# A change to a kernel

A Trainium2 kernel in raw Bass. Each change is traced through the code before it is run; then its result is given, and at the end why.

## The inputs

From the reference program:

~~~python
kernel_name = 'mk_early_fusion_embed_d1_tok_img768_r4_cdc8c9'
~~~

The reference program's inputs, by name, type and shape:

~~~text
x: float32 [64, 3, 96, 96]
x_txt: int32 [64, 32]
L0_tok_W: float32 [192, 768]
L0_tok_b: float32 [192]
L0_tok_pos: float32 [1, 36, 192]
L0_txt_tok_embed: float32 [50257, 768]
L0_txt_W1: float32 [192, 768]
L0_txt_b1: float32 [192]
L0_txt_W2: float32 [192, 192]
L0_txt_b2: float32 [192]
L0_attn_w_qkv: float32 [576, 192]
L0_attn_b_qkv: float32 [576]
L0_attn_w_proj: float32 [192, 192]
L0_attn_b_proj: float32 [192]
L0_ffn_w_fc_sh: float32 [192, 192]
L0_ffn_w_proj_sh: float32 [192, 192]
L0_ffn_w1: float32 [8, 192, 192]
L0_ffn_w2: float32 [8, 192, 192]
L0_ffn_router_w: float32 [8, 192]
L0_ffn_balance_bias: float32 [8]
~~~

## The kernel

This version passes the check below. Parts that the changes do not touch are left out, as marked.

~~~python
from contextlib import ExitStack
import concourse.bass as bass
from concourse import mybir
F32 = mybir.dt.float32
F16 = mybir.dt.float16
BF16 = mybir.dt.bfloat16
I16 = mybir.dt.int16
I32 = mybir.dt.int32
ALU = mybir.AluOpType
ACT = mybir.ActivationFunctionType
X = mybir.AxisListType.X
XY = mybir.AxisListType.XY
RMAX = bass.bass_isa.ReduceOp.max
P = 128
B = 64
C = 192
C1 = C - P
# ... lines 18 to 21 left out
N = NI + NT
T = B * N
TT = T // P
H = 12
HD = C // H
MW = 6356
PAIRS = H // 2
NQ = 64
# ... lines 30 to 36 stand in the diff
UC = (U + P - 1) // P
HB = 7
WEIGHED = E * C // P
W2M = UC - 1
# ... lines 41 to 45 left out
H16 = 1024.0
C0 = 0.35815147
def pipeline(eng, stages, groups):
    last = max(lag for _, lag in stages)
    lead = last + 2 + (groups - last) % 2
    def step(s):
        for fn, lag in stages:
            if 0 <= s - lag < groups:
                fn(s - lag, (s - lag) % 2, (s - lag) // 2)
    for s in range(lead):
        step(s)
    with eng.Fori(0, (groups - lead) // 2) as i:
        for p in (0, 1):
            for fn, lag in stages:
                g = lead + p - lag
                fn(i * 2 + g, g % 2, i + g // 2)
    for s in range(groups, groups + last):
        step(s)
def program(nc, x, x_txt, tok_W, tok_b, tok_pos, embed, W1, b1, W2, b2, w_qkv, b_qkv, w_proj, b_proj,
            w_fc_sh, w_proj_sh, w1, w2, router_w, balance_bias, ident_c, headmask_c, select_c, lower_c, out):
    ctx = ExitStack()
    with ctx:
# ... lines 68 to 70 left out
        def sem(name):
            if name not in sems:
                sems[name] = ctx.enter_context(nc.semaphore(name))
            return sems[name]
        def wait(eng, name, value):
            if isinstance(value, int) and value <= 0:
                return
            eng.wait_ge(sem(name), value)
# ... lines 79 to 94 left out
        ps = ctx.enter_context(nc.psum_tensor("ps", [P, 8, 512], F32))
        used = [0]
        def misc(words, dt=F32, rows=P):
            a = used[0]
            used[0] += words
            assert used[0] <= MW, used[0]
            v = M[0:rows, a:a + words]
            return v if dt == F32 else v.bitcast(dt)
        ident = sb("ident", [P, P])
        ident_b = sb("ident_b", [P, P], BF16)
# ... lines 105 to 117 left out
        idx = R1[:, 4928:4944].bitcast(I32)
# ... lines 119 to 124 left out
        WROWS = [([(0, P, 0)], 0), ([(C, P, 0)], P), ([(P, C1, 0), (C + P, C1, C1)], 2 * P),
                 ([(2 * C, 96, 0)], 2 * C), ([(2 * C + 96, 96, 0)], 2 * C + 96),
                 ([(3 * C, 96, 0)], 0), ([(3 * C + 96, 96, 0)], 96)]
        WJ = [(parts[-1][1] + parts[-1][2], at) for parts, at in WROWS]
        wq_rows = R2[:, 2700:2700 + 7 * 2 * P].rearrange("p (j c) -> p j c", j=7)
        wqT0 = misc(3 * C // 2, F16)
        wqT1 = misc(3 * C // 2, F16)
        wpb0 = misc(C // 2, BF16)
        wpb1 = misc(C // 2, BF16, rows=C1)
        wscale = misc(8)
        wtmp = R2[:, 4500:4500 + 7 * C].rearrange("p (j c) -> p j c", j=7)
        vrow = misc(C)
        prow = misc(C)
        bprow = misc(C)
        bvrow = misc(C)
# ... lines 140 to 143 left out
        xT = R2[:, 14336:14336 + 3 * 272].bitcast(F16).rearrange("p (a k t) -> p a k t", a=2, k=3)
# ... lines 145 to 147 left out
        extr = misc(4 * 16).rearrange("p (m k g) -> p m k g", m=2, k=2)
        QK0 = R2[:, 0:B * QKW // 2].bitcast(BF16).rearrange("p (b w) -> p b w", b=B)
        QK1 = R2[:, B * QKW // 2:B * QKW].bitcast(BF16).rearrange("p (b w) -> p b w", b=B)
        VQ = R0[0:N, 0:B * C // 2].bitcast(BF16).rearrange("p (b c) -> p b c", b=B)
# ... lines 152 to 164 stand in the diff
            a = w0[0]
            w0[0] += words
            assert w0[0] <= 4 * T
            v = R0[:, a:a + words]
            return v if dt == F32 else v.bitcast(dt)
        w1_ = [2 * T]
        def r1(words, dt=F32):
            a = w1_[0]
            w1_[0] += words
            assert w1_[0] <= B * C
            v = R1[:, a:a + words]
# ... lines 176 to 195 stand in the diff
                return r, k, 4 * r + k
            return r, b, 8 + 3 * (r - 2) + b
        PARTS = [(0, 4, 0), (2, 3, 8)]
# ... lines 199 to 207 stand in the diff
        xn2 = R1[:, 0:TT * 2 * P].rearrange("p (i c) -> p i c", i=TT)
        CT = R1[0:32, 8704:8704 + T // 2].bitcast(BF16)
        hr = R1[:, 0:7 * 256].rearrange("p (a t) -> p a t", a=HB)
        hc = R1[:, 1792:1792 + 7 * 256].rearrange("p (a t) -> p a t", a=HB)
        hs = R1[:, 3584:3584 + 7 * 256].rearrange("p (a t) -> p a t", a=HB)
        hh = [R1[:, 5376 + 896 * k:5376 + 896 * (k + 1)].bitcast(F16).rearrange("p (a t) -> p a t", a=HB) for k in range(2)]
# ... lines 214 to 217 left out
        w1s = [R2[:, U * k:U * (k + 1)].bitcast(F16) for k in range(2)]
        w2s = [R2[:, 2 * U + 1344 * k:2 * U + 1344 * (k + 1)].bitcast(F16).rearrange("p (m c) -> p m c", m=UC) for k in range(2)]
        XS = R2[:, 6144:6144 + 3 * T // 2].bitcast(F16).rearrange("p (k t) -> p k t", k=3)
# ... lines 221 to 224 left out
        rws = [R2[:, 15056 + 8 * k:15064 + 8 * k].bitcast(F16).rearrange("p (k e) -> p k e", k=2) for k in range(2)]
        rw_rows = R2[0:E, 15072:15072 + C + C1]
# ... lines 227 to 232 left out
        xs = R0[:, 0:768].bitcast(F16).rearrange("p (a k t) -> p a k t", a=2, k=3)
        cts = R0[0:32, 1024:1280].bitcast(BF16).rearrange("p (a t) -> p a t", a=2)
        C3 = misc(TT * 16, BF16).rearrange("p (i e) -> p i e", i=TT)
        csum = misc(2 * TT).rearrange("p (k i) -> p k i", k=2)
        turns = []
        def turn(pieces, rows, cols, dst):
            turns.append((pieces, rows, cols, dst))
# ... lines 240 to 245 left out
        for j, (m, at) in enumerate(WJ):
            d0, d1, end = (wqT0, wqT1, 2 * P) if j < 5 else (wpb0, wpb1, C)
            turn([(wq_rows[0:m, j, 0:P], m, 0)], P, m, d0[:, at:at + m])
# ... lines 249 to 280 left out
        def s1(k, rows=P):
            return sc[0:rows, k:k + 1]
        @block.sync
        def _(sp):
            sp.dma_start(ident[:, :], ident_c).then_inc(sem("consts"), 16)
# ... lines 286 to 314 left out
            def store_text(t, par, half):
                sp.wait_ge(sem("h_added"), t + 1)
                sp.dma_start(hv[bass.ds(t * 4, 4), NI:N, :], tstage[:, par, :]).then_inc(sem(f"t_stored{par}"), 16)
            pipeline(sp, [(store_text, 0)], 16)
# ... lines 319 to 335 left out
            def load_seqs(par, b, n):
                sp.dma_start(st0[:, par, 0:n], QK0[:, b, :]).then_inc(sem(f"st_qk{par}"), 16)
                sp.dma_start(st1[:, par, 0:n, 0:3 * NQ], QK1[0:C1, b, 0:3 * NQ]).then_inc(sem(f"st_qk{par}"), 16)
                sp.dma_start(st1[:, par, 0:n, 3 * NQ:QKW], QK1[C1:P, b, 3 * NQ:QKW]).then_inc(sem(f"st_qk{par}"), 16)
            def load_four(g, par, half):
# ... lines 341 to 344 left out
                load_seqs(par, bass.ds(g * 4, 4), 4)
            def load_two(g, par, half):
                wait(sp, "scored", 32 + g - 1)
# ... lines 348 to 354 stand in the diff
                src = w1[e] if e < E else w_fc_sh
                sp.dma_start(w1a[:, e * C:(e + 1) * C], src[0:P, :]).then_inc(sem("ffn_w"), 16)
                for k in range(2):
                    sp.dma_start(w1a[C1 * k:C1 * (k + 1), U + e * C:U + (e + 1) * C], src[P:C, :]).then_inc(sem("ffn_w"), 16)
            sp.dma_start(w2a[:, 0:UC - 2, :], w2.rearrange("e h c -> (e h) c").rearrange("(m p) c -> p m c", p=P)).then_inc(sem("ffn_w"), 16)
            sp.dma_start(w2a[:, UC - 2, :], w_proj_sh[0:P, :]).then_inc(sem("ffn_w"), 16)
            sp.dma_start(w2a[0:C1, UC - 1, :], w_proj_sh[P:C, :]).then_inc(sem("ffn_w"), 16)
# ... lines 362 to 369 left out
            def store(g, par, half):
                sp.wait_ge(sem("out_ready"), g + 1)
                sp.dma_start(ov[:, bass.ds(g * 2, 2), :], ost[:, par]).then_inc(sem(f"stored{par}"), 16)
            def load_x(g, par, half):
                wait(sp, "h_used", (g - 1) * UC)
                t = bass.ds(g * 256, 256)
                sp.dma_start(xs[:, par], XS[:, :, t]).then_inc(sem(f"xs{par}"), 16)
                sp.dma_start(cts[:, par], CT[:, t]).then_inc(sem(f"xs{par}"), 16)
            pipeline(sp, [(load_x, 0), (store, 2)], TT // 2)
# ... lines 379 to 381 left out
        def _(pool):
# ... lines 383 to 385 left out
            for t in range(16):
                if t >= 2:
                    pool.wait_ge(sem("pat_psum"), t - 1)
                pool.indirect_dma_start(emb[:, t % 2, :], None, embed,
                                        bass.IndirectOffsetOnAxis(ap=idx[:, t:t + 1], axis=0)).then_inc(sem(f"emb{t % 2}"), 16)
# ... lines 391 to 394 left out
            def normalise(g, par, half):
                pool.wait_ge(sem("ln_done"), 1 if isinstance(g, int) and g < 4 else 2)
                wait(pool, "x_psum", g - 1)
                b4 = bass.ds(g * 4, 4)
                v = xn[:, par, :, 0:C]
                pool.tensor_tensor(v, hb[:, b4, :], mv[:, b4, 0:1].to_broadcast([N, 4, C]), ALU.subtract).then_inc(sem("centred"), 1)
                pool.wait_ge(sem("centred"), g + 1)
                pool.tensor_tensor(v, v, rs[:, 2, b4].unsqueeze(2).to_broadcast([N, 4, C]), ALU.mult).then_inc(sem("xn"), 1)
            def v_bias(g, par, half):
                pool.wait_ge(sem("v_scaled"), g * 2 + 2)
                v = yv[:, bass.ds(g * 4, 4), :]
                pool.tensor_tensor(v, v, bvrow[0:N, :].unsqueeze(1).to_broadcast([N, 4, C]), ALU.add).then_inc(sem("v_stored"), 1)
            pipeline(pool, [(normalise, 0), (v_bias, 2)], 16)
            reduce_pair(Q_MX, "q_minmax")
            barrier(pool, "pool")
            def leftovers(c, par, half):
                pool.wait_ge(sem("q_rounded"), c + 1)
                for k, (_, _, QK, rows, _) in enumerate(QKPARTS):
                    if k == 1:
                        wait(pool, "scored", 4 * c - 2)
                    last = pool.tensor_tensor(QK[rows, bass.ds(c * 8, 8), 2 * NQ:3 * NQ].rearrange("p b (h i) -> p b h i", i=NL),
                                              qt[rows, par, k, :, 2 * NQ:2 * NQ + NL].unsqueeze(2).to_broadcast([rows.stop, 8, 16, NL]),
                                              headmask[rows, k, :].unsqueeze(1).unsqueeze(3).to_broadcast([rows.stop, 8, 16, NL]),
                                              ALU.mult)
                last.then_inc(sem("qk_chunk"), 1)
# ... lines 420 to 440 stand in the diff
            pool.partition_all_reduce(sc[:, G2:G4 + 1], sc[:, W_M1:W_M3 + 1], P, RMAX).then_inc(sem("w_reduced"), 1)
            for i in range(TT // 2):
                pool.wait_ge(sem("y2_a"), i + 1)
                y = y2[:, 2 * i:2 * i + 2, :]
                pool.tensor_tensor(y, y, bprow.unsqueeze(1).to_broadcast([P, 2, C]), ALU.add).then_inc(sem("y2"), 1)
            pool.wait_ge(sem("y2_minmax"), 1)
            pool.partition_all_reduce(sc[:, G0:G0 + 2], sc[:, Y_MX:Y_MX + 2], P, RMAX).then_inc(sem("reduced"), 1)
            def low_part(dst, ws, high, n):
                pool.wait_ge(sem("w_high"), n)
                pool.tensor_tensor(dst, ws, high, ALU.subtract).then_inc(sem("w_low"), 1)
            low_part(w1s[1], w1a, w1s[0], 1)
            low_part(w2s[1][:, 0:W2M, :], w2a[:, 0:W2M, :], w2s[0][:, 0:W2M, :], 2)
            low_part(w2s[1][0:C1, W2M, :], w2a[0:C1, W2M, :], w2s[0][0:C1, W2M, :], 3)
# ... lines 454 to 466 left out
        def _(act):
            def copy(out_, in_):
                return act.activation(out_, in_, ACT.Copy)
            def ident_(out_, in_, scale=1.0, bias=0.0):
                return act.activation(out_, in_, ACT.Identity, scale=scale, bias=bias)
            act.wait_ge(sem("consts"), 48)
            copy(ident_b[:, :], ident[:, :]).then_inc(sem("ident_b"), 1)
            for n in range(EMBED_TURNS):
                _, rows, cols, dst = turns[n]
                act.wait_ge(sem("w_psum"), n + 1)
                copy(dst, ps[0:rows, n % 2, 0:cols]).then_inc(sem("w_turned"), 1)
            def turned_text(t, par, half):
                act.wait_ge(sem("pat_psum"), t + 1)
                wait(act, "z_psum", t - 1)
                copy(patT[:, par, 0:384], ps[:, 2 * par, 0:384]).then_inc(sem("patT_a"), 1)
# ... lines 482 to 496 left out
            for q in range(4):
                if q < 3:
                    by_patch(q + 1, 0)
                for wp in range(GRID):
# ... lines 501 to 503 left out
                    copy(patT[:, n % 2, 0:288], ps[:, 2 * (n % 2), 0:288]).then_inc(sem("patT_a"), 1)
# ... lines 505 to 507 left out
            def twice(g, par, half):
                act.wait_ge(sem("xn"), g + 1)
                copy(xn[:, par, :, C:2 * P], xn[:, par, :, P:C]).then_inc(sem("xn_twice"), 1)
            def x_high(g, par, half):
                act.wait_ge(sem("x_psum"), g + 1)
                wait(act, "v_psum", (g - 1) * 2)
                act.activation(xT[:, par, 0:3:2, :], ps[:, 0:2, 0:272], ACT.Copy, scale=X_UNIT).then_inc(sem("x_high"), 1)
            def evac_qk(g, par, half):
                act.wait_ge(sem("qk_psum"), g + 1)
                cols = bass.ds(g * 272, 272)
                for j in range(3):
                    last = ident_(yqk[:, j, cols], ps[:, 2 + j, 0:272], scale=wscale[:, j:j + 1], bias=biases[:, 2 + j:3 + j])
# ... lines 520 to 524 left out
            pipeline(act, [(twice, 0), (x_high, 0), (evac_qk, 1), (more_roots, 0)], 16)
            barrier(act, "act")
            def to_halves(c, par, half):
                wait(act, "qk_chunk", c - 1)
                b8 = bass.ds(c * 8, 8)
                for k, (q, kk, _, rows, krows) in enumerate(QKPARTS):
                    t = qt[:, par, k]
                    for dst, src, r, scale in ((t[rows, :, 0:NQ], q[rows, b8, 0:NQ], rows, Q_EV),
                                               (t[rows, :, NQ:2 * NQ], q[rows, b8, 0:NQ], rows, Q_OD),
                                               (t[rows, :, 2 * NQ:2 * NQ + NL], q[rows, b8, NQ:N], rows, Q_INV),
                                               (t[krows, :, 2 * NQ + NL:QTW], kk[krows, b8, :], krows, Q_INV)):
                        last = ident_(dst, src, scale=sc[r, scale:scale + 1], bias=sc[r, T2:T2 + 1])
                last.then_inc(sem("q_added"), 1)
            pipeline(act, [(to_halves, 0)], 8)
            act.wait_ge(sem("qk_chunk"), 8)
            for n in range(2):
                bs = slice(32 * n, 32 * n + 32)
# ... lines 542 to 571 stand in the diff
            ident_(oT[1], oT[1], scale=s1(O_SC, C1), bias=s1(T2, C1)).then_inc(sem("o_added"), 1)
            act.wait_ge(sem("w_unit"), 1)
            act.wait_ge(sem("ffn_w"), 16 * 33)
            for ws, high, s_ in ((w1a, w1s[0], W_S1), (w2a[:, 0:W2M, :], w2s[0][:, 0:W2M, :], W_S2),
                                 (w2a[0:C1, W2M, :], w2s[0][0:C1, W2M, :], W_S2)):
                chain(act, "scalar_step", ident_(ws, ws, scale=s1(s_, ws.shape[0])))
                copy(high, ws).then_inc(sem("w_high"), 1)
# ... lines 579 to 581 left out
            copy(xn2[:, :, C:2 * P], xn2[:, :, P:C])
            barrier(act, "act")
            act.wait_ge(sem("rw_psum"), 1)
            chain(act, "scalar_step", ident_(rwT, ps[:, 5, 0:2 * E].rearrange("p (k e) -> p k e", k=2), scale=s1(W_S3)))
            copy(rws[0], rwT).then_inc(sem("rw_high"), 1)
            for i in range(TT // 2):
                act.wait_ge(sem("x2_psum"), i + 1)
                src = ps[:, i % 2, :].rearrange("p (k i t) -> p k i t", k=2, i=2)
                act.activation(XS[:, 0:3:2, 2 * P * i:2 * P * (i + 1)].rearrange("p k (i t) -> p k i t", i=2), src,
                               ACT.Copy, scale=X_UNIT).then_inc(sem("X_high"), 1)
            act.wait_ge(sem("routed"), TT // 2)
            act.activation(scr[0], ps[:, 2, 0:TT * E].rearrange("p (i e) -> p i e", e=E), ACT.Sigmoid, scale=s1(W_RU)).then_inc(sem("sigmoid"), 1)
            act.wait_ge(sem("ffn_c"), 32)
            copy(sel_b, sel_w).then_inc(sem("sel_b"), 1)
            for q in range(5):
                act.wait_ge(sem("ct_psum"), q + 1)
                n = min(8, TT - 8 * q) * P
                copy(CT[:, 1024 * q:1024 * q + n], ps[0:32, 3 + q % 2, 0:n // 2].bitcast(BF16)).then_inc(sem("CT"), 1)
            barrier(act, "act")
            def relu(g, m, par, n, half):
# ... lines 602 to 604 left out
                act.activation(hr[0:rows, m % HB, :], ps[0:rows, m % 2, 0:256], ACT.Relu, scale=H_UNIT).then_inc(sem("relu"), 1)
            def high(g, m, par, n, half):
# ... lines 607 to 609 left out
                copy(hh[0][0:rows, m % HB, :], hs[0:rows, m % HB, :]).then_inc(sem("high"), 1)
            chunks([(relu, 0), (high, 3)])(act)
        @block.vector
        def _(dve):
            def ch(ins):
                chain(dve, "vector_step", ins)
# ... lines 616 to 663 left out
            for n in range(EMBED_TURNS, len(turns)):
                _, rows, cols, dst = turns[n]
                dve.wait_ge(sem("w_psum"), n + 1)
                dve.tensor_copy(dst, ps[0:rows, n % 2, 0:cols]).then_inc(sem("w_turned"), 1)
# ... lines 668 to 715 left out
            def x_low(g, par, half):
                dve.wait_ge(sem("x_high"), g + 1)
                dve.scalar_tensor_tensor(xT[:, par, 1, :], ps[:, 0, 0:272], X_UNIT, xT[:, par, 0, :], ALU.mult, ALU.subtract)
                dve.scalar_tensor_tensor(xT[C1:P, par, 2, :], ps[C1:P, 1, 0:272], X_UNIT, xT[C1:P, par, 2, :],
                                         ALU.mult, ALU.subtract).then_inc(sem("xT"), 1)
            def scale_v(g, par, half):
                for k in range(2):
                    dve.wait_ge(sem("v_psum"), g * 2 + k + 1)
                    tt(yv[:, bass.ds(g * 4 + 2 * k, 2), :], ps[0:N, 5 + k, 0:2 * C].rearrange("p (b c) -> p b c", b=2),
                       vrow[0:N, :].unsqueeze(1).to_broadcast([N, 2, C]), ALU.mult).then_inc(sem("v_scaled"), 1)
            def extremes_qkv(g, par, half):
# ... lines 727 to 729 left out
                at = bass.ds(g, 1)
# ... lines 731 to 733 left out
                dve.tensor_reduce(extr[0:N, 1, 1, at], v, XY, ALU.min).then_inc(sem("qkv_extremes"), 1)
# ... lines 735 to 782 left out
            ts(VQ, vt, s1(Q_CAPM, N), H16 + 512.0, ALU.min, ALU.subtract)
            dve.wait_ge(sem("extremes"), 32)
            ch(dve.tensor_reduce(s1(A_MX), rowmax, XY, ALU.max))
# ... lines 786 to 791 left out
            ch(ts(s1(A_K1), s1(A_K1), HD ** -0.5, None, ALU.mult))
            ch(ts(sc[:, A_MX:A_MX + 2], sc[:, G0:G0 + 2], s1(A_K1), None, ALU.mult))
            scale_of(A_MX, A_NMN, A_S, A_INV, A_CAP)
            ch(ts(s1(A_CAP), s1(A_CAP), H16 + 512.0, None, ALU.add))
            ch(dve.memset(s1(A_M16), H16 + 512.0))
            ch(tt(s1(A_KK), s1(A_K1), s1(A_INV), ALU.mult))
            ch(ts(s1(A_NKK), s1(A_KK), -1.0, None, ALU.mult))
            ch(dve.reciprocal(s1(A_IS), s1(A_S)))
            def floor_(k, tmp):
                ch(ts(s1(tmp), s1(k), MAGIC, MAGIC, ALU.add, ALU.subtract))
                ch(tt(s1(T1), s1(tmp), s1(k), ALU.is_gt))
                ch(tt(s1(tmp), s1(tmp), s1(T1), ALU.subtract))
                ch(ts(s1(T1), s1(k), 4194304.0, None, ALU.is_gt))
                ch(tt(s1(T0), s1(k), s1(tmp), ALU.subtract))
# ... lines 806 to 808 left out
            ch(ts(s1(A_B), s1(A_A), MAGIC, MAGIC, ALU.add, ALU.subtract))
# ... lines 810 to 812 left out
            ch(dve.reciprocal(s1(A_IA), s1(A_A)))
            ch(ts(s1(A_NA), s1(A_A), -1.0, None, ALU.mult))
# ... lines 815 to 819 left out
            ch(ts(s1(A_BH), s1(A_A), H16, -H16, ALU.mult, ALU.add))
            ch(ts(s1(T0), s1(A_B), 0.5, None, ALU.mult))
            ch(tt(s1(A_BH), s1(A_BH), s1(T0), ALU.subtract))
            ch(tt(s1(T0), s1(T0), s1(T0), ALU.mult))
# ... lines 824 to 830 stand in the diff
            ch(ts(rmq, rmq, s1(A_CAP), None, ALU.min))
# ... lines 832 to 887 stand in the diff
            dve.wait_ge(sem("reduced"), 3)
            ch(ts(sc[:, O_MX:O_MX + 2], sc[:, G0:G0 + 2], s1(Q_S), None, ALU.mult))
            scale_of(O_MX, O_NMN, O_S, O_INV, O_CAPM)
# ... lines 891 to 900 left out
            ch(dve.tensor_reduce(s1(T0, C1), w2a[0:C1, W2M, :], X, ALU.max, apply_absolute_value=True))
            ch(tt(s1(W_M2, C1), s1(W_M2, C1), s1(T0, C1), ALU.max))
            dve.drain().then_inc(sem("w_max"), 1)
            dve.wait_ge(sem("o_added"), 2)
            ts(oq[0], oT[0], s1(O_CAPM), MAGIC, ALU.min, ALU.subtract)
            ts(oq[1], oT[1], s1(O_CAPM, C1), MAGIC, ALU.min, ALU.subtract).then_inc(sem("oq"), 1)
            for i in range(TT // 2):
                dve.wait_ge(sem("y2_psum"), i + 1)
                tt(y2[:, 2 * i:2 * i + 2, :], ps[:, i % 4, 0:2 * C].rearrange("p (j c) -> p j c", j=2),
                   prow.unsqueeze(1).to_broadcast([P, 2, C]), ALU.mult).then_inc(sem("y2_a"), 1)
            dve.wait_ge(sem("w_reduced"), 1)
            ch(ts(sc[:, W_E1:W_E3 + 1], sc[:, G2:G4 + 1], 2.0 ** -25, None, ALU.max))
            ch(ts(sc[:, W_E1:W_E3 + 1].bitcast(I32), sc[:, W_E1:W_E3 + 1].bitcast(I32), 0x7F800000, None, ALU.bitwise_and))
# ... lines 914 to 943 left out
            tt(rws[1], rwT, rws[0], ALU.subtract).then_inc(sem("rw_low"), 1)
            for i in range(TT // 2):
# ... lines 946 to 949 left out
                dve.scalar_tensor_tensor(XS[C1:P, 2, t], src[C1:P, 1], X_UNIT, XS[C1:P, 2, t], ALU.mult, ALU.subtract).then_inc(sem("X"), 1)
# ... lines 951 to 986 left out
            def low(g, m, par, n, half):
# ... lines 988 to 990 left out
                tt(hh[1][0:rows, m % HB, :], hs[0:rows, m % HB, :], hh[0][0:rows, m % HB, :], ALU.subtract).then_inc(sem("low"), 1)
# ... lines 992 to 1000 left out
        def _(pe):
            def mm(o, a, b, start=True, stop=True):
                return pe.matmul(o, a, b, start=start, stop=stop, skip_group_check=True)
            pe.wait_ge(sem("consts"), 48)
            pe.wait_ge(sem("w_rows"), 48)
            def turn_weights(first, end):
                for n in range(first, end):
                    pieces, rows, cols, dst = turns[n]
# ... lines 1009 to 1050 left out
            for q in range(4):
                pe.wait_ge(sem("by_patch_a"), q + 1)
                pe.wait_ge(sem("by_patch_b"), q + 1)
                for wp in range(GRID):
# ... lines 1055 to 1057 left out
                    for k in range(KC):
                        c, half = k // 2, k % 2
                        src = xp[:, q % 2, c, (2 * wp + half) * P:(2 * wp + half + 1) * P]
                        last = pe.transpose(ps[:, 2 * (n % 2) + k // 3, (k % 3) * 96:(k % 3) * 96 + 96], src, ident[0:96, 0:96])
# ... lines 1062 to 1066 left out
            def turn_x(g, par, half):
                pe.wait_ge(sem("xn_twice"), g + 1)
                wait(pe, "xT", g)
                for k in range(4):
                    pe.transpose(ps[:, 0, k * N:(k + 1) * N], xn[:, par, k, 0:P], ident[0:N, 0:N])
                    last = pe.transpose(ps[:, 1, k * N:(k + 1) * N], xn[:, par, k, P:2 * P], ident[0:N, 0:N])
                last.then_inc(sem("x_psum"), 1)
            def qkv(g, par, half):
# ... lines 1075 to 1077 left out
                for j in range(3):
                    o, u = ps[:, 2 + j, 0:272], slice(j * P, (j + 1) * P)
                    mm(o, wqT0[:, u], hi, True, False)
                    mm(o, wqT0[:, u], lo, False, False)
                    last = mm(o, wqT1[:, u], both, False, True)
                last.then_inc(sem("qk_psum"), 1)
                for k in range(2):
                    wait(pe, "v_scaled", g * 2 + k - 1)
                    for b in range(2):
                        t = slice((2 * k + b) * N, (2 * k + b + 1) * N)
                        o = ps[0:N, 5 + k, b * C:(b + 1) * C]
                        mm(o, hi[:, t], wqT0[:, 2 * C:3 * C], True, False)
                        mm(o, lo[:, t], wqT0[:, 2 * C:3 * C], False, False)
                        last = mm(o, both[:, t], wqT1[:, 2 * C:3 * C], False, True)
                    last.then_inc(sem("v_psum"), 1)
            pipeline(pe, [(turn_x, 0), (qkv, 1)], 16)
            barrier(pe, "pe")
            def scores(g, base, par, at):
                for b in range(2):
                    for j in range(PAIRS):
                        st = st0 if j < 4 else st1
                        rows = slice(32 * (j % 4), 32 * (j % 4) + 32)
                        bank, k, _ = score_slot(b, j)
# ... lines 1101 to 1110 stand in the diff
            def first_scores(g, par, half):
                pe.wait_ge(sem(f"st_qk{par}"), (half + 1) * 48)
                for k in range(2):
                    wait(pe, "extremes", g * 2 + k - 1)
                    scores(g * 2 + k, 4 * k, par, 2 * k)
            def second_scores(g, par, half):
                pe.wait_ge(sem(f"st_qk{par}"), (8 + half + 1) * 48)
                wait(pe, "dist", g)
# ... lines 1119 to 1148 stand in the diff
                wait(pe, "y2_a", i - 3)
                for j in range(2):
                    t = slice((2 * i + j) * P, (2 * i + j + 1) * P)
                    o = ps[:, i % 4, j * C:(j + 1) * C]
                    mm(o, oq[0][:, t], wpb0, True, False)
                    last = mm(o, oq[1][:, t], wpb1, False, True)
# ... lines 1155 to 1157 left out
            pe.transpose(ps[:, 5, 0:E], rw_rows[:, 0:P], ident[0:E, 0:E])
            pe.transpose(ps[:, 5, E:2 * E], rw_rows[:, P:2 * P], ident[0:E, 0:E]).then_inc(sem("rw_psum"), 1)
            def route(i):
                pe.wait_ge(sem("X"), i + 1)
                for j in range(2):
                    o = ps[:, 2, (2 * i + j) * E:(2 * i + j + 1) * E]
                    hi, lo, both = (XS[:, k, (2 * i + j) * P:(2 * i + j + 1) * P] for k in range(3))
                    mm(o, hi, rws[0][:, 0, :], True, False)
                    mm(o, hi, rws[1][:, 0, :], False, False)
                    mm(o, lo, rws[0][:, 0, :], False, False)
                    mm(o, both, rws[0][:, 1, :], False, False)
                    last = mm(o, both, rws[1][:, 1, :], False, True)
                last.then_inc(sem("routed"), 1)
            pe.wait_ge(sem("rw_low"), 1)
            for i in range(TT // 2):
                wait(pe, "X", i - 1)
                for j in range(2):
                    pe.transpose(ps[:, i % 2, j * P:(j + 1) * P], xn2[:, 2 * i + j, 0:P], ident[:, :])
                    last = pe.transpose(ps[:, i % 2, (2 + j) * P:(3 + j) * P], xn2[:, 2 * i + j, P:2 * P], ident[:, :])
# ... lines 1177 to 1182 left out
            for q in range(5):
                wait(pe, "CT", q - 1)
                for k in range(min(8, TT - 8 * q)):
                    last = pe.transpose(ps[0:32, 3 + q % 2, k * 64:(k + 1) * 64].bitcast(BF16), C3[:, 8 * q + k, :], ident_b[:, :])
                last.then_inc(sem("ct_psum"), 1)
            barrier(pe, "pe")
            def up(g, m, par, n, half):
# ... lines 1190 to 1199 left out
                mm(o, w1s[1][:, v], xs[:, par, 2], False, True).then_inc(sem("h_psum"), 1)
            def weights(g, m, par, n, half):
                for e in range(E):
# ... lines 1203 to 1208 left out
                    mm(ps[:, 2 + e % 2, 0:256], sel_b[:, e * C:e * C + P], cts[:, par]).then_inc(sem("c_psum"), 1)
# ... lines 1210 to 1238 left out
    rows = np.arange(32)
# ... lines 1240 to 1259 left out
~~~

## The check

Each version is built for the chip and then run in the instruction-level simulator with its race detector on. The run must end, and the outputs must be finite and agree with the reference within bounds. A version can fail by a data race, a semaphore race, a deadlock, NaN or inf, wrong values, a read of memory that it has not written, or a refusal by the build. The simulator fills memory that was never written with NaN and refuses most reads of bytes that still belong to an earlier tile. The race detector takes semaphore waits and drains, with what follows from them, as order. Queue order serves between TensorE's matmuls and transposes, except in the row-tile case below; on another engine it does not order a compute instruction's write after an earlier compute instruction's read, whatever the distance. It also counts as data races, when nothing orders them, two engines on one PSUM bank and 32-partition quadrant, reads included; two matmuls from different row tiles of one tiling mode into one bank and quadrant; and two Pool instructions in which different Q7 cores both read or both write the same 16 partitions, the cores being counted from each operand's start partition. A wait on an engine's compute instruction covers its earlier compute instructions. Most reads of SBUF or PSUM bytes last written under another tensor's name are refused, padding included.

## Change 1, to the kernel above

~~~diff
--- before.py
+++ after.py
@@ -30,7 +30,9 @@
 NL = N - NQ
 FRONT = 768
 KC = FRONT // P
-SLOTS = PAIRS + 1
+SLOTS = 2 * PAIRS + 1
+LEFT = 10
+P_UNIT = 2.0 ** -111
 QKW = 3 * NQ + N
 E = 8
 U = (E + 1) * C
@@ -152,13 +154,13 @@
         QTW = 2 * NQ + NL + N
         qt = R0[:, 3 * T:3 * T + 4 * 8 * QTW // 2].bitcast(F16).rearrange("p (a k b w) -> p a k b w", a=2, k=2, b=8)
         vt = R0[0:N, B * C // 2:B * C].bitcast(F16).rearrange("p (b c) -> p b c", b=B)
-        CW = 2 * SLOTS * N
+        CW = SLOTS * N
         st0 = misc(4 * QKW, BF16).rearrange("p (a b w) -> p a b w", a=2, b=4)
         st1 = misc(4 * QKW, BF16, rows=C1).rearrange("p (a b w) -> p a b w", a=2, b=4)
         stv = misc(2 * 2 * C, BF16, rows=N).rearrange("p (a b h c) -> p a b h c", a=2, b=2, h=2)
-        rowmax = misc(32 * 2 * SLOTS).rearrange("p (g s) -> p g s", g=32)
+        rowmax = misc(32 * (SLOTS + 1)).rearrange("p (g s) -> p g s", g=32)
         gmin = misc(64)
-        rmq = misc(32 * SLOTS, F16).rearrange("p (g s) -> p g s", g=32)
+        rmq = misc(32 * (SLOTS + 1) // 2, F16).rearrange("p (g s) -> p g s", g=32)
         oT = [R1[:, 0:T], R1[0:C1, T:2 * T]]
         w0 = [B * C // 2]
         def r0(words, dt=F32):
@@ -176,20 +178,24 @@
             return v if dt == F32 else v.bitcast(dt)
         def slots(v):
             return v.rearrange("p (s k) -> p s k", k=N)
-        Dq = [slots(r0(CW // 2, F16)) for _ in range(2)]
-        Qq = [slots(r0(CW // 2, F16)) for _ in range(2)]
-        PW = [slots(r0(CW // 2, I16)) for _ in range(2)]
-        sq = [slots(r0(CW)) for _ in range(2)]
-        wv = [slots(r1(CW)) for _ in range(2)]
+        Dq = [slots(r0(CW // 2 + N // 2, F16)) for _ in range(2)]
+        Qq = [r0(CW // 2, F16) for _ in range(2)]
+        PW = r0(CW // 2, I16)
+        sq = r0(CW)
+        wv = [slots(r0(CW)) for _ in range(2)]
         L = [slots(r0(CW)) for _ in range(2)]
-        yb = [slots(r1(CW // 2, F16)) for _ in range(2)]
-        Pb = [slots(r0(CW // 2, BF16)) for _ in range(2)]
-        PT = [r0(SLOTS * P, BF16)[0:N].rearrange("p (b s q) -> p b s q", b=2, s=SLOTS) for _ in range(2)]
-        S = misc(3 * 4 * SLOTS).rearrange("p (a k s) -> p a k s", a=2, k=3)
-        top = [slots(r0(CW // 2, BF16)) for _ in range(2)]
+        yb = [r0(CW // 2, BF16) for _ in range(2)]
+        Pb = [r0(CW // 2, BF16) for _ in range(2)]
+        ex = [slots(r1(CW // 2, BF16)) for _ in range(2)]
+        PT = [r1(SLOTS * P // 2, BF16)[0:N].rearrange("p (s q) -> p s q", s=SLOTS) for _ in range(2)]
+        ident_h = r1(P // 2, F16)
+        minus_a = r1(P // 2, F16)
+        S = misc(3 * 2 * SLOTS).rearrange("p (a k s) -> p a k s", a=2, k=3)
+        def flat(v):
+            return v.rearrange("p s k -> p (s k)")
         def score_slot(b, j):
             if j == PAIRS:
-                return 2 + b, 2, 8 + 3 * b + 2
+                return 2, 2, LEFT
             r = j % 4
             if r < 2:
                 k = 2 * b + j // 4
@@ -199,9 +205,11 @@
         def score_part(base, part):
             bank, k, _ = PARTS[part]
             return ps[:, base + bank:base + bank + 2, 0:k * N].rearrange("p a (s k) -> p a s k", k=N)
-        pPT = ps[0:N, 4:6, 0:SLOTS * P // 2].bitcast(BF16).rearrange("p b (s q) -> p b s q", s=SLOTS)
-        pO = [ps[:, 6, 0:4 * N].rearrange("p (b c t) -> p b c t", b=2, c=2),
-              ps[:, 7, 0:4 * N].rearrange("p (b c t) -> p b c t", b=2, c=2)]
+        HALVES = [range(0, 7), range(7, SLOTS)]
+        pPT = ps[0:N, 4, 0:7 * P // 2].bitcast(BF16).rearrange("p (s q) -> p s q", s=7)
+        rem = ps[:, 6:8, :].rearrange("p a c -> p (a c)")[:, 0:CW]
+        REM = [slice(0, 512), slice(512, CW)]
+        pO = ps[:, 5, 0:4 * N].rearrange("p (b c t) -> p b c t", b=2, c=2)
         oq = [R0[:, 0:T // 2].bitcast(BF16), R0[0:C1, T // 2:T].bitcast(BF16)]
         y2 = R0[:, T:T + TT * C].rearrange("p (i c) -> p i c", i=TT)
         hf = R0[:, T + TT * C:T + 2 * TT * C].rearrange("p (i c) -> p i c", i=TT)
@@ -348,7 +356,14 @@
                 load_seqs(par, bass.ds(g * 2, 2), 2)
             pipeline(sp, [(load_four, 0)], 16)
             barrier(sp, "sp")
-            pipeline(sp, [(load_two, 0)], 32)
+            def spread_v(g, par, half):
+                wait(sp, "o_summed", g - 1)
+                for b in range(2):
+                    for a in range(2):
+                        sp.dma_start(stv[:, par, b, a].rearrange("p (j h d) -> p j h d", h=2, d=HD)[:, :, a, :],
+                                     VQ[:, bass.ds(g * 2 + b, 1), :].rearrange("p o (j h d) -> p (o j) h d", h=2, d=HD)[:, :, a, :]).then_inc(sem(f"v_spread{par}"), 16)
+            sp.wait_ge(sem("v_cleared"), 1)
+            pipeline(sp, [(load_two, 0), (spread_v, 5)], 32)
             barrier(sp, "sp")
             sp.dma_start(hf, h_dram.rearrange("(i p) c -> p i c", p=P)).then_inc(sem("hf"), 16)
             for e in range(E + 1):
@@ -420,21 +435,17 @@
             pipeline(pool, [(leftovers, 0)], 8)
             reduce_pair(A_MX, "a_minmax")
             barrier(pool, "pool")
+            def excess(g, par, half):
+                pool.wait_ge(sem("two_thirds"), g + 1)
+                wait(pool, "pbits", g)
+                wait(pool, "probs", g - 1)
+                pool.tensor_tensor(ex[par], wv[par], S[:, par, 2, :].unsqueeze(2).to_broadcast([P, SLOTS, N]),
+                                   ALU.subtract).then_inc(sem("excess"), 1)
             def quotient_bits(g, par, half):
                 pool.wait_ge(sem("total"), g + 1)
                 pool.tensor_tensor(L[par].bitcast(I32), L[par].bitcast(I32), wv[par].bitcast(I32), ALU.subtract).then_inc(sem("log2"), 1)
-                wait(pool, "probs", g - 1)
-                pool.tensor_tensor(top[par], wv[par], S[:, par, 2, :].unsqueeze(2).to_broadcast([P, 2 * SLOTS, N]),
-                                   ALU.subtract).then_inc(sem("excess"), 1)
-            def spread_v(g, par, half):
-                wait(pool, "o_summed", g - 1)
-                for a in range(2):
-                    last = pool.tensor_copy(stv[:, par, :, a].rearrange("p b (j h d) -> p b j h d", h=2, d=HD)[:, :, :, a, :],
-                                            VQ[:, bass.ds(g * 2, 2), :].rearrange("p b (j h d) -> p b j h d", h=2, d=HD)[:, :, :, a, :])
-                last.then_inc(sem("v_spread"), 1)
             pool.memset(stv, 0.0).then_inc(sem("v_cleared"), 1)
-            pool.wait_ge(sem("v_cleared"), 1)
-            pipeline(pool, [(quotient_bits, 0), (spread_v, 2)], 32)
+            pipeline(pool, [(excess, 3), (quotient_bits, 2)], 32)
             barrier(pool, "pool")
             reduce_pair(O_MX, "o_minmax")
             pool.wait_ge(sem("w_max"), 1)
@@ -542,30 +553,35 @@
                 ident_(vt[:, bs, :], yv[:, bs, :], scale=s1(Q_INV, N), bias=s1(T2, N)).then_inc(sem("v_added"), 1)
             barrier(act, "act")
             ident_(rmq[:, :, :], rowmax[:, :, :], scale=s1(A_KK), bias=s1(A_M16)).then_inc(sem("rmq"), 1)
+            def powers(g, par, half):
+                act.wait_ge(sem("quot"), g + 1)
+                wait(act, "w", g)
+                ident_(PW, Qq[par], scale=-128.0, bias=s1(A_PB)).then_inc(sem("power"), 1)
             def squares(g, par, half):
                 act.wait_ge(sem("rem"), g + 1)
-                act.activation(sq[par], sq[par], ACT.Square, bias=s1(A_BH)).then_inc(sem("sq"), 1)
-            def signs(g, par, half):
-                act.wait_ge(sem("excess"), g + 1)
-                act.activation(top[par], top[par], ACT.Sign).then_inc(sem("top"), 1)
-            def powers(g, par, half):
-                act.wait_ge(sem("quot"), g + 1)
-                wait(act, "w", g - 1)
-                ident_(PW[par], Qq[par], scale=-128.0, bias=s1(A_PB)).then_inc(sem("power"), 1)
+                wait(act, "w", g)
+                act.activation(sq, rem, ACT.Square, bias=s1(A_BH)).then_inc(sem("sq"), 1)
             def exponent(g, par, half):
                 act.wait_ge(sem("log2"), g + 1)
                 wait(act, "pbits", g - 1)
-                ident_(yb[par], L[par].bitcast(I32), scale=2.0 ** -23, bias=s1(A_CB)).then_inc(sem("exponent"), 1)
-            def evac_pt(g, par, half):
-                act.wait_ge(sem("pt_psum"), g + 1)
-                wait(act, "o_summed", g - 1)
-                copy(PT[par], pPT).then_inc(sem("PT"), 1)
+                ident_(yb[par], flat(L[par]).bitcast(I32), scale=-128.0 * 2.0 ** -23, bias=s1(A_CB)).then_inc(sem("exponent"), 1)
+            def evac_pt(g, par, k):
+                act.wait_ge(sem("pt_psum"), g * 2 + k + 1)
+                if k == 0:
+                    wait(act, "o_summed", g - 1)
+                h = HALVES[k]
+                copy(PT[par][:, h.start:h.stop, :], pPT[:, 0:len(h), :]).then_inc(sem("PT"), 1)
+            def evac_first(g, par, half):
+                evac_pt(g, par, 0)
+            def evac_second(g, par, half):
+                evac_pt(g, par, 1)
             def evac_o(g, par, half):
                 act.wait_ge(sem("o_summed"), g + 1)
                 b = bass.ds(g * 2, 2)
-                copy(oT[0].rearrange("p (b n) -> p b n", n=N)[:, b, :], pO[par][:, :, 0, :])
-                copy(oT[1].rearrange("p (b n) -> p b n", n=N)[:, b, :], pO[par][0:C1, :, 1, :]).then_inc(sem("o_out"), 1)
-            pipeline(act, [(powers, 0), (squares, 0), (evac_pt, 3), (exponent, 1), (signs, 1), (evac_o, 4)], 32)
+                act.activation(oT[0].rearrange("p (b n) -> p b n", n=N)[:, b, :], pO[:, :, 0, :], ACT.Copy, scale=1.0 / P_UNIT)
+                act.activation(oT[1].rearrange("p (b n) -> p b n", n=N)[:, b, :], pO[0:C1, :, 1, :], ACT.Copy,
+                               scale=1.0 / P_UNIT).then_inc(sem("o_out"), 1)
+            pipeline(act, [(evac_first, 5), (powers, 1), (squares, 1), (exponent, 3), (evac_o, 7), (evac_second, 5)], 32)
             barrier(act, "act")
             act.wait_ge(sem("o_scalars"), 1)
             ident_(oT[0], oT[0], scale=s1(O_SC), bias=s1(T2)).then_inc(sem("o_added"), 1)
@@ -824,7 +840,9 @@
             ch(tt(s1(A_K0), s1(A_C), s1(T0), ALU.subtract))
             ch(ts(s1(A_CL), s1(A_A), 30.0, H16, ALU.mult, ALU.add))
             ch(ts(s1(A_SB), s1(A_IA), -H16, H16 - 0.5 + 2.0 ** -10, ALU.mult, ALU.add))
-            ch(dve.memset(s1(A_CB), H16 + 1.5 + 2.0 ** -12))
+            ch(dve.memset(s1(A_CB), 128.0 * (190.5 - 2.0 ** -12)))
+            ch(dve.tensor_copy(ident_h, ident[:, :]))
+            ch(ts(minus_a, ident[:, :], s1(A_NA), None, ALU.mult))
             ch(dve.memset(s1(A_PB), 128.0 * (127.0 + 1.0 + H16) + 64.0))
             barrier(dve, "dve")
             dve.wait_ge(sem("rmq"), 1)
@@ -832,56 +850,47 @@
             ch(ts(rmq, rmq, -512.0, None, ALU.add))
             def distances(g, par, half):
                 dve.wait_ge(sem("scored"), 32 + g + 1)
+                wait(dve, "rem", g - 1)
                 D = Dq[par]
                 for part, (_, k, s0) in enumerate(PARTS):
                     m = rmq[:, bass.ds(g, 1), s0:s0 + 2 * k].rearrange("p o (a s) -> p (o a) s", a=2)
-                    for a in range(2):
-                        last = dve.scalar_tensor_tensor(D[:, s0 + k * a:s0 + k * (a + 1), :], score_part(0, part)[:, a],
-                                                        s1(A_NKK), m[:, a, :].unsqueeze(2).to_broadcast([P, k, N]),
-                                                        ALU.mult, ALU.add)
+                    last = dve.scalar_tensor_tensor(D[:, s0:s0 + 2 * k, :].rearrange("p (a s) k -> p a s k", a=2), score_part(0, part),
+                                                    s1(A_NKK), m.unsqueeze(3).to_broadcast([P, 2, k, N]), ALU.mult, ALU.add)
                 last.then_inc(sem("dist"), 1)
             def clamp(g, par, half):
                 dve.wait_ge(sem("dist"), g + 1)
-                D = Dq[par]
+                D = flat(Dq[par][:, 0:SLOTS])
                 ts(D, D, H16, s1(A_CL), ALU.max, ALU.min).then_inc(sem("clamped"), 1)
             def quotients(g, par, half):
                 dve.wait_ge(sem("clamped"), g + 1)
-                ts(Qq[par], Dq[par], s1(A_IA), s1(A_SB), ALU.mult, ALU.add).then_inc(sem("quot"), 1)
-            def remainders(g, par, half):
-                dve.wait_ge(sem("quot"), g + 1)
-                dve.scalar_tensor_tensor(sq[par], Qq[par], s1(A_NA), Dq[par], ALU.mult, ALU.add).then_inc(sem("rem"), 1)
+                wait(dve, "power", g - 1)
+                ts(Qq[par], flat(Dq[par][:, 0:SLOTS]), s1(A_IA), s1(A_SB), ALU.mult, ALU.add).then_inc(sem("quot"), 1)
             def weights(g, par, half):
                 dve.wait_ge(sem("sq"), g + 1)
                 dve.wait_ge(sem("power"), g + 1)
-                wait(dve, "top", g - 1)
-                W = wv[par]
-                dve.scalar_tensor_tensor(W, sq[par], s1(A_K0), PW[par].rearrange("p s k -> p (s k)").bitcast(BF16).rearrange("p (s k) -> p s k", k=N),
-                                         ALU.add, ALU.mult).then_inc(sem("w"), 1)
+                wait(dve, "excess", g - 1)
+                dve.scalar_tensor_tensor(flat(wv[par]), sq, s1(A_K0), PW.bitcast(BF16), ALU.add, ALU.mult).then_inc(sem("w"), 1)
             def weight_sums(g, par, half):
                 dve.wait_ge(sem("w"), g + 1)
                 dve.tensor_reduce(S[:, par, 0, :], wv[par], X, ALU.add).then_inc(sem("wsum"), 1)
             def totals(g, par, half):
                 dve.wait_ge(sem("wsum"), g + 1)
                 ts(S[:, par, 1, :], S[:, par, 0, :], 1.0 / 3.0, None, ALU.mult).then_inc(sem("third"), 1)
-                ts(S[:, par, 2, :], S[:, par, 0, :], 2.0 / 3.0, None, ALU.mult)
+                ts(S[:, par, 2, :], S[:, par, 0, :], 2.0 / 3.0, None, ALU.mult).then_inc(sem("two_thirds"), 1)
                 dve.wait_ge(sem("third"), g + 1)
                 wait(dve, "exponent", g - 1)
-                dve.scalar_tensor_tensor(L[par], wv[par], 1.0 / 6.0, S[:, par, 1, :].unsqueeze(2).to_broadcast([P, 2 * SLOTS, N]),
+                dve.scalar_tensor_tensor(L[par], wv[par], 1.0 / 6.0, S[:, par, 1, :].unsqueeze(2).to_broadcast([P, SLOTS, N]),
                                          ALU.mult, ALU.add).then_inc(sem("total"), 1)
             def prob_bits(g, par, half):
                 dve.wait_ge(sem("exponent"), g + 1)
-                wait(dve, "pt_psum", g - 1)
-                pi = Pb[par].rearrange("p s k -> p (s k)").bitcast(I16)
-                ts(pi, yb[par].rearrange("p s k -> p (s k)"), -128.0, 128.0 * (H16 + 127.0), ALU.mult, ALU.add).then_inc(sem("pbits"), 1)
-            def mask(g, par, half):
+                wait(dve, "pt_psum", g * 2 - 2)
+                ts(Pb[par].bitcast(I16), yb[par], -128.0 * 176.0, 0.0, ALU.add, ALU.max).then_inc(sem("pbits"), 1)
+            def probabilities(g, par, half):
                 dve.wait_ge(sem("pbits"), g + 1)
-                ts(Pb[par], Pb[par], 384.0, 384.0, ALU.add, ALU.subtract).then_inc(sem("masked"), 1)
-            def probabilities(g, par, half):
-                dve.wait_ge(sem("masked"), g + 1)
-                dve.wait_ge(sem("top"), g + 1)
-                tt(Pb[par], Pb[par], top[par], ALU.max).then_inc(sem("probs"), 1)
-            pipeline(dve, [(distances, 0), (clamp, 0), (quotients, 0), (remainders, 0), (weights, 1), (prob_bits, 2),
-                           (weight_sums, 1), (mask, 2), (totals, 1), (probabilities, 2)], 32)
+                dve.wait_ge(sem("excess"), g + 1)
+                dve.scalar_tensor_tensor(Pb[par], flat(ex[par]), P_UNIT, Pb[par], ALU.min, ALU.max).then_inc(sem("probs"), 1)
+            pipeline(dve, [(clamp, 1), (quotients, 1), (prob_bits, 4), (probabilities, 4), (weight_sums, 2), (totals, 2),
+                           (weights, 1), (distances, 0)], 32)
             barrier(dve, "dve")
             minmax([(P, oT[0], X), (C1, oT[1], X)], O_MX)
             dve.drain().then_inc(sem("o_minmax"), 1)
@@ -1101,10 +1110,10 @@
                         for a in range(2):
                             mm(ps[NQ * a:NQ * (a + 1), base + bank, k * N:(k + 1) * N],
                                st[rows, par, at + b, NQ * a:NQ * (a + 1)], st[rows, par, at + b, 3 * NQ:QKW])
-                for b in range(2):
-                    bank, k, _ = score_slot(b, PAIRS)
-                    for a in range(2):
-                        o = ps[NQ * a:NQ * (a + 1), base + bank, k * N:(k + 1) * N]
+                bank, k, _ = score_slot(0, PAIRS)
+                for c in range(2):
+                    for b in range(2):
+                        o = ps[NQ * b:NQ * (b + 1), base + bank + c, k * N:(k + 1) * N]
                         mm(o, st0[:, par, at + b, 2 * NQ:3 * NQ], st0[:, par, at + b, 3 * NQ:QKW], True, False)
                         last = mm(o, st1[:, par, at + b, 2 * NQ:3 * NQ], st1[:, par, at + b, 3 * NQ:QKW], False, True)
                 last.then_inc(sem("scored"), 1)
@@ -1119,30 +1128,42 @@
                 scores(g, 0, par, 0)
             pipeline(pe, [(first_scores, 0)], 16)
             barrier(pe, "pe")
-            def turn_p(g, par, half):
-                pe.wait_ge(sem("probs"), g + 1)
-                wait(pe, "PT", g)
-                for s in range(2 * SLOTS):
-                    last = pe.transpose(pPT[:, s // SLOTS, s % SLOTS, :], Pb[par][:, s, :], ident_b[:, :])
+            def remainders(g, par, half):
+                pe.wait_ge(sem("quot"), g + 1)
+                wait(pe, "sq", g)
+                D = flat(Dq[par][:, 0:SLOTS])
+                for cols in REM:
+                    mm(rem[:, cols], ident_h, D[:, cols], True, False)
+                    last = mm(rem[:, cols], minus_a, Qq[par][:, cols], False, True)
+                last.then_inc(sem("rem"), 1)
+            def turn_p(g, par, k):
+                if k == 0:
+                    pe.wait_ge(sem("probs"), g + 1)
+                wait(pe, "PT", g * 2 + k)
+                for i, at in enumerate(HALVES[k]):
+                    last = pe.transpose(pPT[:, i, :], slots(Pb[par])[:, at, :], ident_b[:, :])
                 last.then_inc(sem("pt_psum"), 1)
+            def turn_first(g, par, half):
+                turn_p(g, par, 0)
+            def turn_second(g, par, half):
+                turn_p(g, par, 1)
             def sum_v(g, par, half):
-                pe.wait_ge(sem("PT"), g + 1)
-                pe.wait_ge(sem("v_spread"), g + 1)
-                wait(pe, "o_out", g - 1)
-                pt = PT[par].rearrange("p b s q -> p (b s) q")
+                pe.wait_ge(sem("PT"), g * 2 + 2)
+                pe.wait_ge(sem(f"v_spread{par}"), half * 64 + 64)
+                wait(pe, "o_out", g)
                 for b in range(2):
-                    left = pt[:, score_slot(b, PAIRS)[2], :]
+                    left = PT[par][:, LEFT, NQ * b:NQ * (b + 1)]
                     for j in range(PAIRS):
                         rows = slice(32 * (j % 4), 32 * (j % 4) + 32)
-                        main = pt[:, score_slot(b, j)[2], :]
-                        o = pO[par][rows, b, j // 4, :]
+                        main = PT[par][:, score_slot(b, j)[2], :]
+                        o = pO[rows, b, j // 4, :]
                         for a in range(2):
                             mm(o[:, 0:NQ], stv[:, par, b, a, 32 * j:32 * j + 32], main[:, NQ * a:NQ * (a + 1)], a == 0, a == 1)
                         for a in range(2):
                             h = 2 * j + a
                             last = mm(o[:, NQ:N], stv[:, par, b, a, 32 * j:32 * j + 32], left[:, NL * h:NL * (h + 1)], a == 0, a == 1)
                 last.then_inc(sem("o_summed"), 1)
-            pipeline(pe, [(second_scores, 0), (turn_p, 3), (sum_v, 4)], 32)
+            pipeline(pe, [(turn_first, 5), (remainders, 1), (second_scores, 0), (turn_second, 5), (sum_v, 6)], 32)
             barrier(pe, "pe")
             pe.wait_ge(sem("oq"), 1)
             for i in range(TT // 2):
~~~

### Trace

1. The diff in order.
 - Constants: SLOTS 7→13, LEFT=10, P_UNIT=2^-111.
 - Buffers: CW, rowmax, rmq, all softmax scratch in R0/R1, S; new ident_h, minus_a, ex; PW and sq single.
 - PSUM: pPT bank 4, pO bank 5, rem banks 6-7.
 - SP: spread_v becomes four DMAs, `v_spread{par}`.
 - Pool: excess split off; spread_v removed.
 - ACT: signs gone, evac in two halves, exponent into bf16, evac_o scaled.
 - DVE: constants, 14-slot distances, no mask, new stage order.
 - PE: leftover scores regrouped, remainders by matmul, turns in halves, sum_v.

2. Space. 272 = 4N, so N=68, T=4352, CW=884. R0 from 6144: 952+884+442+884+1768+1768+884+884 = 8466, reaching 14610 of 17408. R1 from 8704: 884+1664+64+64 = 2676, reaching 11380 of 12288. In misc, rowmax stays 448, rmq 224, and S falls from 84 to 78. Everything fits. VQ (words 0-6143) and oT (0-8703 of R1) are clear of it.

3. Slots. Heads fill 0-7 (banks 0, 1), 8, 9 (bank 2) and 11, 12 (bank 3); the leftover is 10, at bank 2, k=2. Is slot 13, which distances still reads, written? `for c in range(2)` writes `base + bank + c`, so bank 3, k=2 gets the same leftovers. Batch b goes to partitions 64b..64b+63, and sum_v reads `PT[par][:, LEFT, NQ * b:NQ * (b + 1)]` with NL*h+4 ≤ 48. The two agree. Bank r takes K=32 matmuls from row tile 32r only; leftovers in banks 2 and 3 were also present before, so no new same-mode row-tile pair arises.

4. Distances now passes [P,2,k,N] operands. Is the pattern legal? Output is contiguous; the PSUM input steps 512 words for a, then k*N contiguous; rmq is 2k contiguous with a zero step. Each reduces to at most two free dimensions, though unmerged it is three. The Trainium skill does not give this instruction's dimension limit, so a residual doubt about the build remains.

5. Dq. `wait(dve, "rem", g - 1)` precedes the write: rem(g-2) means PE finished reading, after it had waited quot(g-2), so DVE's own clamp and quotient reads are covered too. Qq: `wait(dve, "power", g - 1)` covers ACT; PE's read of g-2 is covered because DVE's earlier weights(g-2) waited sq, which followed rem. ident_h and minus_a are written by DVE before its barrier, PE reads after its own. Their R1 words overlay old yv; vt was made from yv under v_added and DVE then wrote VQ from vt. The wait between is left out.

6. Remainders. Two column ranges, 512 and 372, lie in banks 6 and 7; each range is a True then False pair, so `first_mm` harms no open group. `wait(pe, "sq", g)` protects ACT's read. All operands are F16, and D - A*Qq stays exact in fp32 while A is an integer below 2048; A comes from data, and nothing suggests a larger one.

7. Single PW and sq: powers and squares wait w≥g, that is weights(g-1) complete. wv: weights(g) waits excess≥g-1. Does that cover Pool's quotient_bits(g-2) read? Pool has quotient_bits at lag 2 and excess at lag 3, so quotient_bits(g-2) was queued before excess(g-2), and a wait covers earlier instructions. DVE's totals read is covered through total. S: slots 0 and 2 are released by the same excess wait (Pool waited two_thirds); slot 1 by exponent, which prob_bits(g-2) waited earlier in that step.

8. L: totals waits exponent≥g-1. yb: exponent waits pbits≥g-1. ex: excess waits probs≥g-1. Pb: prob_bits waits pt_psum≥2g-2, which is turn_second(g-2). PT: evac_first waits o_summed≥g-1, and evac_second follows it. Bank 4: turns wait PT≥2g+k, so ACT has read the previous half. Bank 5: sum_v waits o_out≥g. All of these close.

9. Values. Formerly e = 127-n, with +384-384 in fp32 wiping out n≥16. Now the bf16 value near 128*(190.5-l) lies in 16384-32768 where its step is 128; subtracting 128*176 gives field 16-n, with `max` 0. So n=15 gives 2^-126, a normal number, n≥16 gives 0, n=0 gives 2^-111. For l above 62 the step shrinks, but the result is negative and becomes 0. The eps of 2^-12 survives: fp32 step at 24384 is 2^-9, or 2^-16 in l. The min/max with P_UNIT replaces Sign: positive excess gives 2^-111, negative keeps Pb. evac_o multiplies by 2^111. Values match.

10. spread_v. Removed Pool copies are replaced by DMAs [68,6,16], bf16 to bf16, shapes equal; `(o j)` with o=1 is 6 steps of 32. `sp.wait_ge(sem("v_cleared"), 1)` keeps them after the memset. Four DMAs give 64 per group per parity; sum_v waits 64*half+64. Could the next same-parity DMA confuse the count? It waits o_summed≥g-1, after sum_v(g-2) passed its wait, so no.

11. Deadlock at middle step s=12.
 - DVE: clamp, quotients(11) need dist from step 11; prob_bits(8) needs exponent(8), ACT step 11; probabilities(8) needs excess(8), Pool step 11; weights(11) needs squares(11) and excess(9).
 - Pool: excess(9) needs pbits(8), issued earlier in DVE's step; quotient_bits(10) needs totals(10), also before weights.
 - PE: turn_first(7) needs probs(7) from step 11, remainders(11) needs quotients(11), second_scores(12) needs dist(11), turn_second(7) needs evac_first(7), sum_v(6) needs spread(6) from SP step 11.
 - ACT: evac_first(7) needs turn_first(7), squares(11) needs remainders(11), exponent(9) needs Pool step 11, evac_o(5) needs sum_v(5), evac_second(7) needs turn_second(7).
 
 No cycle. SP's spread_v(7) waits sum_v(5), PE step 11.

12. First and last trips. Non-positive integer waits are skipped. Leads are PE 8, ACT 10, DVE 6, Pool 6, SP 8; remaining counts 24, 22, 26, 26, 24 are even, and register waits begin at positive values. Tail steps finish each lag; PE's final sum_v(31) has its evac_second and DMA.

13. No order or value fault was found. The riskiest new access is DVE overwriting Dq/Qq that PE now reads, closed by `wait(dve, "rem", g - 1)`. Remaining doubts are the wider distances pattern and the size of A. The forecast is a pass.

Verdict before the run: it passes the check (chance of passing: 77 in 100).

### Result

The version passed the check. It also gave the right result on a Trainium2 chip.

## Why change 1 passed

A near version failed with a data race:

~~~text
PsumBankConflict: PSUM bank conflict (core 0): DVE READ(ps) and the earlier PE WRITE(ps) both use PSUM bank 2, partitions 0-31, and nothing orders them: the earlier instruction is PE instruction #2420 and engine DVE is only synchronized with PE instructions through #2403.
Prior Instruction I-6693 :  PE Matmult out=[dt.float32@ps_set+1292:[[4096, 32], [1, 4]]] in=[dt.bfloat16@R1_set+20460:[[24576, 68], [1, 4]], dt.bfloat16@M_set+7568:[[12712, 68], [1, 32]]] start_tensor_calc=False stop_tensor_calc=True tile_size=(128, 32) tile_position=(0, 0) 
[cut]
~~~

From that version to this one (the hunks that bear on the fault; 2 others are left out):

~~~diff
--- before.py
+++ after.py
@@ -206,8 +206,9 @@
             bank, k, _ = PARTS[part]
             return ps[:, base + bank:base + bank + 2, 0:k * N].rearrange("p a (s k) -> p a s k", k=N)
-        pPT = ps[0:N, 4:6, :].rearrange("p a c -> p (a c)")[:, 0:SLOTS * P // 2].bitcast(BF16).rearrange("p (s q) -> p s q", s=SLOTS)
+        HALVES = [range(0, 7), range(7, SLOTS)]
+        pPT = ps[0:N, 4, 0:7 * P // 2].bitcast(BF16).rearrange("p (s q) -> p s q", s=7)
         rem = ps[:, 6:8, :].rearrange("p a c -> p (a c)")[:, 0:CW]
         REM = [slice(0, 512), slice(512, CW)]
-        pO = [ps[:, 2 + k, 3 * N:7 * N].rearrange("p (b c t) -> p b c t", b=2, c=2) for k in range(2)]
+        pO = ps[:, 5, 0:4 * N].rearrange("p (b c t) -> p b c t", b=2, c=2)
         oq = [R0[:, 0:T // 2].bitcast(BF16), R0[0:C1, T // 2:T].bitcast(BF16)]
         y2 = R0[:, T:T + TT * C].rearrange("p (i c) -> p i c", i=TT)
@@ -565,15 +566,21 @@
                 wait(act, "pbits", g - 1)
                 ident_(yb[par], flat(L[par]).bitcast(I32), scale=-128.0 * 2.0 ** -23, bias=s1(A_CB)).then_inc(sem("exponent"), 1)
-            def evac_pt(g, par, half):
-                act.wait_ge(sem("pt_psum"), g + 1)
-                wait(act, "o_summed", g - 1)
-                copy(PT[par], pPT).then_inc(sem("PT"), 1)
+            def evac_pt(g, par, k):
+                act.wait_ge(sem("pt_psum"), g * 2 + k + 1)
+                if k == 0:
+                    wait(act, "o_summed", g - 1)
+                h = HALVES[k]
+                copy(PT[par][:, h.start:h.stop, :], pPT[:, 0:len(h), :]).then_inc(sem("PT"), 1)
+            def evac_first(g, par, half):
+                evac_pt(g, par, 0)
+            def evac_second(g, par, half):
+                evac_pt(g, par, 1)
             def evac_o(g, par, half):
                 act.wait_ge(sem("o_summed"), g + 1)
                 b = bass.ds(g * 2, 2)
-                act.activation(oT[0].rearrange("p (b n) -> p b n", n=N)[:, b, :], pO[par][:, :, 0, :], ACT.Copy, scale=1.0 / P_UNIT)
-                act.activation(oT[1].rearrange("p (b n) -> p b n", n=N)[:, b, :], pO[par][0:C1, :, 1, :], ACT.Copy,
+                act.activation(oT[0].rearrange("p (b n) -> p b n", n=N)[:, b, :], pO[:, :, 0, :], ACT.Copy, scale=1.0 / P_UNIT)
+                act.activation(oT[1].rearrange("p (b n) -> p b n", n=N)[:, b, :], pO[0:C1, :, 1, :], ACT.Copy,
                                scale=1.0 / P_UNIT).then_inc(sem("o_out"), 1)
-            pipeline(act, [(evac_pt, 6), (powers, 1), (squares, 1), (exponent, 3), (evac_o, 7)], 32)
+            pipeline(act, [(evac_first, 5), (powers, 1), (squares, 1), (exponent, 3), (evac_o, 7), (evac_second, 5)], 32)
             barrier(act, "act")
             act.wait_ge(sem("o_scalars"), 1)
@@ -1130,14 +1137,19 @@
                     last = mm(rem[:, cols], minus_a, Qq[par][:, cols], False, True)
                 last.then_inc(sem("rem"), 1)
-            def turn_p(g, par, half):
-                pe.wait_ge(sem("probs"), g + 1)
-                wait(pe, "PT", g)
-                for k in range(SLOTS):
-                    last = pe.transpose(pPT[:, k, :], slots(Pb[par])[:, k, :], ident_b[:, :])
+            def turn_p(g, par, k):
+                if k == 0:
+                    pe.wait_ge(sem("probs"), g + 1)
+                wait(pe, "PT", g * 2 + k)
+                for i, at in enumerate(HALVES[k]):
+                    last = pe.transpose(pPT[:, i, :], slots(Pb[par])[:, at, :], ident_b[:, :])
                 last.then_inc(sem("pt_psum"), 1)
+            def turn_first(g, par, half):
+                turn_p(g, par, 0)
+            def turn_second(g, par, half):
+                turn_p(g, par, 1)
             def sum_v(g, par, half):
-                pe.wait_ge(sem("PT"), g + 1)
+                pe.wait_ge(sem("PT"), g * 2 + 2)
                 pe.wait_ge(sem(f"v_spread{par}"), half * 64 + 64)
-                wait(pe, "o_out", g - 1)
+                wait(pe, "o_out", g)
                 for b in range(2):
                     left = PT[par][:, LEFT, NQ * b:NQ * (b + 1)]
@@ -1145,5 +1157,5 @@
                         rows = slice(32 * (j % 4), 32 * (j % 4) + 32)
                         main = PT[par][:, score_slot(b, j)[2], :]
-                        o = pO[par][rows, b, j // 4, :]
+                        o = pO[rows, b, j // 4, :]
                         for a in range(2):
                             mm(o[:, 0:NQ], stv[:, par, b, a, 32 * j:32 * j + 32], main[:, NQ * a:NQ * (a + 1)], a == 0, a == 1)
~~~

The place most easily broken is the bank that holds the attention sums. `distances` reads banks 2 and 3 through `score_part` on DVE while PE fills `pO`. This version sets `pO = ps[:, 5, 0:4 * N]`, a bank that `distances` never touches.

The near version put `pO` at `ps[:, 2 + k, 3 * N:7 * N]`, in columns beside the scores. The message fits: offset 1292 is 2*512 + 3*68 + 64, so PE was writing four leftover columns of a `sum_v` output in bank 2. The DVE reader is likely `distances`. Its `scored` wait covers PE work up to the scores, not a `sum_v` issued after them; the message says DVE was synchronized only through #2403, while the write was #2420. Disjoint columns do not help: by the Trainium skill's PSUM page, two engines must not touch one bank and 32-partition quadrant at once, whatever the address.

Giving `pO` bank 5 leaves the transposes only bank 4. Seven slots take 7*128*2 = 1792 of 2048 bytes, hence `HALVES`, with `wait(pe, "PT", g * 2 + k)` before each refill. With a single `pO`, `wait(pe, "o_out", g)` keeps `sum_v` behind ACT's previous evacuation.

The trace in hindsight. The forecast was right. Steps 3 and 8 decided the bank question: scores in banks 0 to 3, turns in bank 4 behind `PT`, sums in bank 5 behind `o_out`.

Step 13 chose the Dq and Qq overwrites as the riskiest access. It did not name the neighbouring danger, `pO` sharing a bank with the scores that DVE reads, although steps 3 and 8 together rule it out.

Step 5 assumed where `yv` lies and left its protecting wait to unprinted lines; step 6 assumed A below 2048. The pass settles step 4's doubt about the wider operand pattern for the build, and the right result on the chip agrees. For A it shows only that these inputs agree with the reference.

To carry over. When a change moves PSUM buffers, list every engine's accesses per bank and 32-partition quadrant, and check that each wait covers the latest access there; free columns in a bank another engine still reads are not free.
